# A change to a kernel

A Trainium2 kernel in raw Bass for eight cores. Each change is traced through the code before it is run; then its result is given, and at the end why.

## The inputs

From the reference program:

~~~python
kernel_name = 'mk_vit_tower_cls_d1_tok_img768_r4_4e0fca'
~~~

The reference program's inputs, by name, type and shape, before any split over the cores:

~~~text
x: float32 [64, 224, 224, 3]
cls_tok: float32 [1, 1, 192]
L0_tok_W: float32 [192, 768]
L0_tok_b: float32 [192]
L0_tok_cls_token: float32 [1, 1, 192]
L0_tok_pos_embed: float32 [1, 197, 192]
L0_attn_W_attn: float32 [192, 576]
L0_attn_b_attn: float32 [576]
L0_attn_W_proj: float32 [192, 192]
L0_attn_b_proj: float32 [192]
L0_ffn_phi: float32 [64, 16, 192]
L0_ffn_ln_g: float32 [64, 192]
L0_ffn_ln_b: float32 [64, 192]
L0_ffn_w1: float32 [64, 192, 384]
L0_ffn_b1: float32 [64, 384]
L0_ffn_w2: float32 [64, 384, 192]
L0_ffn_b2: float32 [64, 192]
~~~

## The kernel

This version passes the check below. Parts that the changes do not touch are left out, as marked.

~~~python
from contextlib import ExitStack
import concourse.bass as bass
from concourse import mybir
F32 = mybir.dt.float32
F32R = mybir.dt.float32r
ALU = mybir.AluOpType
ACT = mybir.ActivationFunctionType
AX = mybir.AxisListType
def vit_tower(
    nc: bass.Bass,
    xT_in: bass.AP,
    WT_in: bass.AP,
# ... lines 13 to 25 left out
):
    B, _, KC, TOK = xT_in.shape
    EMB = WT_in.shape[2]
    TT = TOK // 2
# ... lines 30 to 32 left out
    HG = 4
    GROUPS = HEADS // HG
    FC = 96
    NX = 2 * w12_in.shape[0]
    SJ = phiT_in.shape[2]
    SLOTS = 128 * SJ
    NPX = SLOTS // NX
# ... lines 40 to 52 left out
    REST = EMB - 128
    YW = EMB + 1
    GE = NX // SJ
    GX = 2 * GE
    WIDE = 3 * HID
    DEN_BLOCKS = (-(-2 * TOK // 32), -(-TOK // 32))
# ... lines 59 to 61 left out
    with ctx:
        def sb(name, shape, dtype=F32):
            return ctx.enter_context(nc.sbuf_tensor(name, shape, dtype))
        def sbp(phase, name, shape, dtype=F32):
            return phase.enter_context(nc.sbuf_tensor(name, shape, dtype))
        def sem(name):
            return ctx.enter_context(nc.semaphore(name))
        def wait_past(eng, signal, value):
            if value > 0:
                eng.wait_ge(signal, value)
        ctx.enter_context(nc.allow_non_contiguous_dma(reason="rows of a token's features or of a patch"))
        ct_d = nc.dram_tensor("combine_scratch", (B, 128, SJ * TOK), F32, kind="Internal").ap()
        ps = ctx.enter_context(nc.psum_tensor("ps", [128, 8, 512], F32))
        ident = sb("ident", [128, 128])
        minus_half = sb("minus_half", [128, 32])
# ... lines 77 to 83 left out
        h2_all = sb("h2_all", [TT, B, 2, EMB])
# ... lines 85 to 88 left out
        Td_all = [sb(f"Td{u}", [128, SJ, TOK]) for u in range(2)]
# ... lines 90 to 93 left out
        phase_a = ExitStack()
# ... lines 95 to 100 left out
        qk_twice = sbp(phase_a, "qk_twice", [128, 2, GROUPS, TOK])
        q_high = sbp(phase_a, "q_high", [128, GROUPS, TOK], F32R)
        xn1T = sbp(phase_a, "xn1T", [FC + 1, 2, TOK])
        bproj = sbp(phase_a, "bproj", [LOADED, EMB])
        mask = sbp(phase_a, "mask", [TT, CAUS])
        qT = sbp(phase_a, "qT", [128, GROUPS, TOK], F32R)
        k_high = sbp(phase_a, "k_high", [128, GROUPS, TOK], F32R)
        k_rest = sbp(phase_a, "k_rest", [128, GROUPS, TOK], F32R)
        S = sbp(phase_a, "S", [TT, HEADS, CAUS])
        vaug = sbp(phase_a, "vaug", [TT, 2, HEADS, 2 * HS])
# ... lines 111 to 120 stand in the diff
        mv1 = sbp(phase_a, "mv1", [TT, 2, 2])
        ve1 = sbp(phase_a, "ve1", [TT, 2])
        rs1 = sbp(phase_a, "rs1", [TT, 2])
        onT = sbp(phase_a, "onT", [128, GROUPS, TOK])
        st2 = sbp(phase_a, "st2", [TT, 2, 6])
        mv2 = sbp(phase_a, "mv2", [TT, 2, 2])
# ... lines 127 to 135 stand in the diff
        turned = [sbp(phase_a, f"turned{part}", [128, 2, blocks, 32]) for part, blocks in enumerate(DEN_BLOCKS)]
        den, rden = [t_[:, 0, :, :] for t_ in turned], [t_[:, 1, :, :] for t_ in turned]
        tok_four = turned[0][:, :, :, :].rearrange("p u b c -> p (u b c)")[:, 0:SJ // 2 * TOK].rearrange(
            "p (j t) -> p j t", j=SJ // 2)
# ... lines 140 to 142 left out
        def Td(i):
            return Td_all[i % 2]
        def xn2(i):
            return xn2_all[:, 2 * (i % 2):2 * (i % 2) + 2, :]
# ... lines 147 to 152 left out
        phi_loaded = sem("phi_loaded")
# ... lines 154 to 160 left out
        ps_set = sem("ps_set")
# ... lines 162 to 164 left out
        phisq_ready = sem("phisq_ready")
        phisum_ready = sem("phisum_ready")
# ... lines 167 to 173 stand in the diff
            eng.dma_start(xT, xT_in[i]).then_inc(x_loaded, 16)
        def load_w(eng, p):
# ... lines 176 to 178 left out
        def setup_sp(sp):
            for c in range(CHUNKS):
# ... lines 181 to 187 stand in the diff
            for c in range(CHUNKS):
                act.dma_start(WT[:, chunk(c), :], WT_in[:, chunk(c), :]).then_inc(first_loaded[c], 16)
# ... lines 190 to 192 left out
            for dst, src in ((gT, gT_in), (bT, bT_in), (b1T, b1T_in)):
                act.dma_start(dst[:, :, :], src).then_inc(cols_loaded, 16)
        def setup_pool(pool):
            pool.memset(ident[:, :], 0.0).then_inc(pool_set, 1)
            pool.memset(minus_half[:, :], -0.5).then_inc(pool_set, 1)
# ... lines 198 to 201 left out
            pool.affine_select(out=ident[:, :], in_=ident[:, :], compare_op=ALU.not_equal, fill=1.0,
# ... lines 203 to 206 left out
                                   pattern=[[-1, TT]], channel_multiplier=1).then_inc(mask_set, 1)
        def setup_phi_pool(pool):
# ... lines 209 to 215 stand in the diff
            dve.memset(vaug[:, :, :, :], 1.0)
            dve.memset(xn1T[FC:FC + 1, 0, :], 1.0)
            dve.memset(xn2_all[:, :, EMB:], 1.0).then_inc(dve_set, 1)
            dve.wait_ge(ident_set, 1)
            dve.tensor_reduce(parity[:, :], ident[:, :].rearrange("p (s u r) -> p s u r", s=4, u=2)[:, :, 1, :],
# ... lines 221 to 232 stand in the diff
                dve.tensor_reduce(phisum[:, c, :], phisq[:, c, :, :].rearrange("f j (p n) -> f p j n", p=NPX),
                                  AX.XY, ALU.add).then_inc(phisum_ready, 1)
            dve.wait_ge(phisum_ready, 2)
            dve.tensor_scalar(phisum[:, :, :], phisum[:, :, :], EPS_NORM, None, ALU.add).then_inc(phieps_ready, 1)
# ... lines 237 to 244 stand in the diff
        hb_ready = sem("hb_ready")
        st1_ready = sem("st1_ready")
# ... lines 247 to 276 left out
        ve2_ready = sem("ve2_ready")
        rs2_ready = sem("rs2_ready")
# ... lines 279 to 284 stand in the diff
        tfour_ready = sem("tfour_ready")
        ttwo_ready = sem("ttwo_ready")
# ... lines 287 to 308 left out
        LAST_TURN_BANK = (5, 0, 1, 2)
        def seg(bank, width=TOK):
# ... lines 311 to 322 left out
        class pe_att:
            @staticmethod
            def first_embed(pe):
                pe.wait_ge(ps_set, 1)
                for c in range(CHUNKS):
                    pe.wait_ge(first_loaded[c], 32)
                    ks = chunk(c)
                    for t in range(2):
                        for k in range(ks.start, ks.stop):
                            mm = pe.matmul(ps[0:TT, 4 + t, 0:EMB], xT[:, k, t * TT:(t + 1) * TT], WT[:, k, :],
                                           start=(k == 0), stop=(k == KC - 1))
                mm.then_inc(Z_ready, 1)
            @staticmethod
            def embed(pe, i, t):
# ... lines 337 to 342 left out
                for k in range(KC):
                    mm = pe.matmul(ps[0:TT, embed_bank(i), t * EMB:(t + 1) * EMB], xT[:, k, t * TT:(t + 1) * TT],
                                   WT[:, k, :], start=(k == 0), stop=(k == KC - 1))
                if t == 1:
                    mm.then_inc(Z_ready, 1)
            @staticmethod
            def turn(pe, i, src, bank, ready, done):
                if i == 0:
                    pe.wait_ge(ident_set, 1)
                pe.wait_ge(ready, i + 1)
                for t in range(2):
                    for c in range(2):
                        mm = pe.transpose(ps[0:FC, bank, c * TOK + t * TT:c * TOK + (t + 1) * TT],
# ... lines 356 to 361 stand in the diff
                        pe.wait_ge(wqk_loaded, 16)
                    pe.wait_ge(xn1T_copied, i + 1)
                    wait_past(pe, v_copied, i)
                o = ps[:, 4 + j // 2, (j % 2) * TOK:(j % 2 + 1) * TOK]
                for c in range(2):
                    n = FC + 1 - c
                    mm = pe.matmul(o, wqk[0:n, c, j, :], xn1T[0:n, c, :], start=(c == 0), stop=(c == 1))
                mm.then_inc(qk_ready, 1)
            @staticmethod
            def v(pe, i):
                if i == 0:
                    pe.wait_ge(wv_loaded, 16)
                for t in range(2):
                    for c in range(2):
                        n = FC + 1 - c
                        mm = pe.matmul(ps[0:TT, 4, t * EMB:(t + 1) * EMB], xn1T[0:n, c, t * TT:(t + 1) * TT],
                                       wv[0:n, c, :], start=(c == 0), stop=(c == 1))
                mm.then_inc(v_ready, 1)
            @staticmethod
            def scores(pe, i, j):
# ... lines 382 to 389 left out
                for lo, n, qs in ((0, TE, slice(0, TT)), (TE, TOK, slice(TT, TOK))):
                    for k, keys in enumerate((k_high, k_rest)):
                        for g in range(HG):
                            head = slice(32 * g, 32 * (g + 1))
                            mm = pe.matmul(ps[0:TT, g, lo:lo + n], qT[head, j, qs], keys[head, j, 0:n],
                                           start=(k == 0), stop=(k == 1))
                mm.then_inc(S_ready, 1)
            @staticmethod
            def probs_turn(pe, i, j):
# ... lines 399 to 403 left out
                for c in range(3):
                    for g in range(HG):
                        mm = pe.transpose(ps[0:TT, c, g * TT:(g + 1) * TT],
                                          S[:, HG * j + g, c * TT:(c + 1) * TT], ident[0:TT, 0:TT])
                mm.then_inc(PT_ready, 1)
            @staticmethod
            def weigh(pe, i, part, embedded):
# ... lines 411 to 417 left out
                for j in ((0, 1), (2,))[part]:
# ... lines 419 to 422 left out
                    for g in range(HG):
                        mm = pe.matmul(o[32 * g:32 * (g + 1), 1, :], vaug[:, 1, HG * j + g, :], PT[:, 2, HG * j + g, :],
                                       start=False, stop=True)
                mm.then_inc(O_ready, 1)
            @staticmethod
            def proj(pe, i):
# ... lines 429 to 431 left out
                for t in range(2):
                    for j in range(GROUPS):
                        mm = pe.matmul(ps[0:TT, proj_bank(i), t * EMB:(t + 1) * EMB], onT[:, j, t * TT:(t + 1) * TT],
                                       wproj[:, j, :], start=(j == 0), stop=(j == GROUPS - 1))
                mm.then_inc(proj_ready, 1)
        class act_att:
            @staticmethod
            def turn(act, i, dst, bank, ready, done):
# ... lines 440 to 445 stand in the diff
                    act.wait_ge(rest_sign_ready, 1)
                act.wait_ge(qk_spread, i + 1)
                wait_past(act, S_ready, i * GROUPS)
                act.activation(q_high[:, :, :], qk_twice[:, 0, :, :], ACT.Copy, scale=rest_sign[:, 0:1]
                               ).then_inc(q_high_ready, 1)
                act.activation(k_high[:, :, :], qk_twice[:, 1, :, :], ACT.Copy).then_inc(k_high_ready, 1)
            @staticmethod
            def v(act, i):
# ... lines 454 to 457 left out
                act.activation(vaug[:, :, :, 0:HS],
                               ps[0:TT, 4, 0:2 * EMB].rearrange("p (t n r) -> p t n r", t=2, r=HS),
                               ACT.Copy).then_inc(v_copied, 1)
# ... lines 461 to 469 left out
            def probs_turn(act, i, j):
# ... lines 471 to 473 left out
                act.activation(PT[:, :, HG * j:HG * (j + 1), :].rearrange("p c g t -> p c (g t)"),
                               ps[0:TT, 0:3, 0:HG * TT],
                               ACT.Copy).then_inc(PT_copied, 1)
# ... lines 477 to 486 left out
        class dve_att:
            @staticmethod
            def embed(dve, i):
# ... lines 490 to 496 left out
                dve.tensor_tensor(h[:, :, :], z, posb[0:TT, :, :], ALU.add).then_inc(h_ready, 1)
                layernorm_stats(dve, i, h, st1, mv1, h_ready, st1_ready, mv1_ready)
            @staticmethod
            def norm1(dve, i):
# ... lines 501 to 519 left out
            def k(dve, i):
                wait_past(dve, S_ready, i * GROUPS)
                dve.wait_ge(q_high_ready, i + 1)
                dve.scalar_tensor_tensor(out=qT[:, :, :], in0=qk_twice[:, 0, :, :], scalar=parity[:, 0:1],
                                         in1=q_high[:, :, :], op0=ALU.mult, op1=ALU.add).then_inc(q_split, 1)
# ... lines 525 to 528 left out
            def softmax(dve, i, j):
# ... lines 530 to 535 left out
                dve.scalar_tensor_tensor(out=s[:, :, 0:TT],
                                         in0=ps[0:TT, 0:HG, 0:TT],
                                         scalar=-SCALE, in1=mask[:, 0:TT].unsqueeze(1).broadcast_to([TT, HG, TT]),
                                         op0=ALU.mult, op1=ALU.add).then_inc(S_masked, 1)
                dve.scalar_tensor_tensor(out=s[:, :, TT:],
                                         in0=ps[0:TT, 0:HG, TE:TE + TOK],
                                         scalar=-SCALE, in1=mask[:, TT:].unsqueeze(1).broadcast_to([TT, HG, TOK]),
                                         op0=ALU.mult, op1=ALU.add).then_inc(S_masked, 1)
# ... lines 544 to 549 left out
            def weigh(dve, i, part):
                js = (slice(0, 2), slice(2, 3))[part]
                n = 2 * i + part + 1
                bank, blocks, width = weigh_bank(i, 2 * part), DEN_BLOCKS[part], (js.stop - js.start) * TOK
# ... lines 554 to 567 left out
                dve.tensor_tensor(onT[:, js, :].rearrange("p j t -> p (j t)"), ps[:, bank, 0:width],
                                  rden[part][:, :, :].rearrange("p b c -> p (b c)")[:, 0:width],
                                  ALU.mult).then_inc(onT_ready, 1)
            @staticmethod
            def resid(dve, i):
                dve.wait_ge(proj_ready, i + 1)
                dve.wait_ge(hb_ready, i + 1)
                dve.tensor_tensor(h2_all[:, i, :, :],
                                  ps[0:TT, proj_bank(i), 0:2 * EMB].rearrange("p (t e) -> p t e", t=2),
                                  hb[:, :, :], ALU.add).then_inc(h2_ready, 1)
                layernorm_stats(dve, i, h2_all[:, i, :, :], st2, mv2, h2_ready, st2_ready, mv2_ready)
            @staticmethod
# ... lines 580 to 589 stand in the diff
            pool.wait_ge(ve_ready, i + 1)
            wait_past(pool, reader, i)
            pool.tensor_tensor(rs[:, :], ve[:, :], minus_half[0:TT, 0:2], ALU.pow).then_inc(rs_ready, 1)
        def logits_bank(i, k):
            return k if i == B - 1 else (6, 7, 5, 3)[k]
        def tokmax_bank(i):
            return 7 if i == B - 1 else 4 if i == B - 2 else 5
        class pe_moe:
            @staticmethod
            def logits(pe, i, k):
# ... lines 600 to 614 stand in the diff
                pe.wait_ge(tpart_ready, i + 1)
                if i < LAST:
                    pe.wait_ge(E_ready, 2 * i + 1)
                for t in range(2):
                    mm = pe.transpose(ps[0:TT, tokmax_bank(i), t * 128:(t + 1) * 128], tok_part[:, t * TT:(t + 1) * TT],
                                      ident[:, :])
                mm.then_inc(tpartT_ready, 1)
            @staticmethod
            def tokmax_spread(pe, i):
                pe.wait_ge(tdiag_ready, i + 1)
                for t in range(2):
                    mm = pe.matmul(ps[:, tokmax_bank(i), 256 + t * TT:256 + (t + 1) * TT], ones[:, :], tok_diag[:, t, :],
                                   start=True, stop=True)
                mm.then_inc(tbc_ready, 1)
            @staticmethod
            def shifted_turn(pe, i, embedded):
# ... lines 631 to 634 left out
                for t in range(2):
                    for j in range(SJ):
                        mm = pe.transpose(ps[0:TT, 4 + 2 * t + j // 4, (j % 4) * 128:(j % 4 + 1) * 128],
                                          Td(i)[:, j, t * TT:(t + 1) * TT], ident[:, :])
                    mm.then_inc(TdT_ready, 1)
            @staticmethod
            def last_turn(pe, k):
                pe.wait_ge(Td_last_ready, k + 1)
                for t in range(2):
                    for u in range(2):
                        mm = pe.transpose(ps[0:TT, LAST_TURN_BANK[k], (2 * t + u) * 128:(2 * t + u + 1) * 128],
                                          Td(LAST)[:, 2 * k + u, t * TT:(t + 1) * TT], ident[:, :])
                mm.then_inc(TdT_last_ready, 1)
            @staticmethod
            def dispatch(pe, i, k):
# ... lines 650 to 653 left out
                if k >= 2 or i == LAST:
                    pe.wait_ge(xs_ready, i * 4 + k - 1)
# ... lines 656 to 662 stand in the diff
            @staticmethod
            def logits(act, i, k):
                act.wait_ge(LT_ready, i * 4 + k + 1)
# ... lines 666 to 668 left out
                act.activation(LT(i)[:, 2 * k:2 * k + 2, :], seg(logits_bank(i, k)), ACT.Copy).then_inc(LT_copied, 1)
            @staticmethod
            def spread(act, i):
                act.wait_ge(tbc_ready, i + 1)
                wait_past(act, U_ready, i)
                act.activation(tok_bc[:, :], ps[:, tokmax_bank(i), 256:256 + TOK], ACT.Copy).then_inc(tbc_copied, 1)
# ... lines 675 to 678 left out
            @staticmethod
            def dispatch(act, i):
# ... lines 681 to 693 stand in the diff
            def rows(act, i, k):
                act.wait_ge(rz_ready, i * 4 + k + 1)
                o = seg(6 + k % 2, EMB + 1)
                for u in range(2):
# ... lines 698 to 700 left out
                    x_ = act.activation(xs[:, j, :], o[:, u, 0:EMB], ACT.Copy, scale=rz[:, j:j + 1])
                x_.then_inc(xs_ready, 1)
        SLOT_PARTS = (slice(0, SJ // 2), slice(SJ // 2, 3 * SJ // 4), slice(3 * SJ // 4, SJ))
        class dve_moe:
            @staticmethod
            def slotmax(dve, i, part):
                js = SLOT_PARTS[part]
                dve.wait_ge(LT_copied, i * 4 + 2 + part)
                dve.tensor_reduce(slot_max[:, js], LT(i)[:, js, :], AX.X, ALU.max).then_inc(smax_ready, 1)
            @staticmethod
            def shift(dve, i, part):
# ... lines 712 to 715 left out
                dve.tensor_tensor(Td(i)[:, js, :], LT(i)[:, js, :],
                                  slot_max[:, js].unsqueeze(2).broadcast_to([128, js.stop - js.start, TOK]),
                                  ALU.subtract).then_inc(Td_ready, 1)
            @staticmethod
            def last_shift(dve, k):
                js = slice(2 * k, 2 * k + 2)
                dve.wait_ge(LT_copied, LAST * 4 + k + 1)
                dve.tensor_reduce(slot_max[:, js], LT(LAST)[:, js, :], AX.X, ALU.max).then_inc(smax_last_ready, 1)
# ... lines 724 to 726 left out
                dve.tensor_tensor(Td(LAST)[:, js, :], LT(LAST)[:, js, :],
                                  slot_max[:, js].unsqueeze(2).broadcast_to([128, 2, TOK]),
                                  ALU.subtract).then_inc(Td_last_ready, 1)
            @staticmethod
            def tokpart(dve, i):
# ... lines 732 to 746 left out
            def tokmax(dve, i):
                dve.wait_ge(tpartT_ready, i + 1)
                dve.tensor_reduce(tok_max[:, :], ps[0:TT, tokmax_bank(i), 0:256].rearrange("p (t n) -> p t n", t=2), AX.X,
                                  ALU.max).then_inc(tmax_ready, 1)
                dve.wait_ge(tmax_ready, i + 1)
                for t in range(2):
                    d = dve.tensor_scalar(tok_diag[:, t, :], ident[0:TT, 0:TT], tok_max[:, t:t + 1], None,
                                          ALU.mult)
                d.then_inc(tdiag_ready, 1)
            @staticmethod
            def dispatch(dve, i, k):
# ... lines 758 to 769 stand in the diff
        ACT_EARLY = ["e.turn1", "e.squares", "e.qk"]
# ... lines 771 to 777 stand in the diff
                   "m.l3", "a.p2", "a.w0", "a.w1", "m.dturn", "m.x0", "m.x1", "a.proj", "m.x2", "m.x3", "z.turn2",
                   "z.l0", "z.l1", "m.tokmax", "z.d0", "z.l2", "z.x0", "z.d1", "m.spread", "z.l3", "z.x1", "z.d2",
                   "z.d3", "z.x2"]
# ... lines 781 to 789 stand in the diff
                        (0, "a.w1"): (7, 4), (0, "a.proj"): (0, 7)}
        def run_pe(pe, i, parts, order=PE_ORDER):
            for s in order:
# ... lines 793 to 798 left out
                if i == -1 and s == "e.turn1":
                    pe_att.first_embed(pe)
                    pe.wait_ge(ps_set, 2)
                if (i, s) in FILLED_EARLY:
                    bank, times = FILLED_EARLY[i, s]
# ... lines 804 to 815 left out
                elif s == "a.v":
                    pe_att.v(pe, i)
                elif s in ("a.s0", "a.s1", "a.s2"):
                    pe_att.scores(pe, i, int(s[3]))
                elif s in ("a.p0", "a.p1", "a.p2"):
                    pe_att.probs_turn(pe, i, int(s[3]))
                elif s in ("a.w0", "a.w1"):
                    pe_att.weigh(pe, i, int(s[3]), min(i + 2, B))
                elif s == "a.proj":
                    pe_att.proj(pe, i)
# ... lines 826 to 832 stand in the diff
                    pe_moe.tokmax_turn(pe, i - 1)
                elif s == "m.spread":
# ... lines 835 to 841 left out
        def run_act(act, i, parts, order=ACT_ORDER):
            for s in order:
# ... lines 844 to 846 left out
                    run_act(act, i - 1, "m", ["m" + s[1:]])
                if s[0] not in parts:
# ... lines 849 to 854 stand in the diff
                    wait_past(act, v_ready, i + 1)
                    act_att.turn(act, i + 1, xn1T, 5, xn1T_ready, xn1T_copied)
                elif s == "e.qk":
                    act_att.qk(act, i + 1)
                elif s == "e.v":
                    act_att.v(act, i + 1)
                elif s in ("a.s0", "a.s1", "a.s2"):
                    act_att.probs(act, i, int(s[3]))
                elif s in ("a.p0", "a.p1", "a.p2"):
# ... lines 864 to 870 stand in the diff
                    act_moe.spread(act, i - 1)
                elif s[:3] == "m.x":
# ... lines 873 to 879 left out
        def run_dve(dve, i, parts, order=DVE_ORDER):
            for s in order:
# ... lines 882 to 893 left out
                elif s == "e.norm1":
                    dve_att.norm1(dve, i + 1)
                elif s in ("e.spread0", "e.spread1"):
                    dve_att.spread(dve, i + 1, int(s[8]))
                elif s == "e.k":
                    dve_att.k(dve, i + 1)
                elif s in ("a.s0", "a.s1", "a.s2"):
                    dve_att.softmax(dve, i, int(s[3]))
                elif s in ("a.weigh0", "a.weigh1"):
                    dve_att.weigh(dve, i, int(s[7]))
                elif s == "a.proj":
# ... lines 905 to 910 stand in the diff
                    dve_moe.tokpart(dve, i - 1)
                elif s == "m.tokmax":
                    dve_moe.tokmax(dve, i - 1)
                elif s in ("m.c0", "m.c1", "m.c2", "m.c3"):
                    dve_moe.last_shift(dve, int(s[3]))
                elif s in ("m.shift1", "m.shift2"):
# ... lines 917 to 919 left out
        def pool_combine(pool, i):
# ... lines 921 to 926 left out
            for j in range(0, SJ, 2):
                u_ = pool.tensor_tensor(Td(i)[:, j:j + 2, :], LT(i)[:, j:j + 2, :],
                                        tok_bc[:, :].unsqueeze(1).broadcast_to([128, 2, TOK]),
                                        ALU.subtract)
            u_.then_inc(U_ready, 1)
        def pool_shift(pool, i):
# ... lines 933 to 936 left out
            pool.tensor_tensor(Td(i)[:, js, :], LT(i)[:, js, :],
                               slot_max[:, js].unsqueeze(2).broadcast_to([128, js.stop - js.start, TOK]),
                               ALU.subtract).then_inc(Td_first_ready, 1)
# ... lines 940 to 945 stand in the diff
                    pool_combine(pool, i - 1)
            if "e" in parts:
# ... lines 948 to 950 left out
                pool.tensor_tensor(hb[:, :, :], h[:, :, :],
                                   bproj[0:TT, :].unsqueeze(1).broadcast_to([TT, 2, EMB]),
                                   ALU.add).then_inc(hb_ready, 1)
            if "a" in parts:
                pool_rstd(pool, i, mv2, ve2, rs2, mv2_ready, ve2_ready, rs2_ready, xn2_ready)
# ... lines 956 to 963 left out
        def all_turns(eng, run, orders=((), (), ()), setup_phi=None):
# ... lines 965 to 1031 left out
        class pe_expert:
            @staticmethod
            def turn(pe, p):
                pe.wait_ge(ehn_ready, 2 * (p + 1))
                wait_past(pe, ehT_ready, p - 1)
                e = 2 * p % GX
                for c in range(3):
                    mm = pe.transpose(ps[:, turn_bank(p), c * 128:(c + 1) * 128],
                                      ein[2 * p // GX][:, e * EMB + c * 128:e * EMB + (c + 1) * 128], ident[:, :])
                mm.then_inc(eh_turned, 1)
# ... lines 1042 to 1047 left out
            def hidden_wide(pe, p, first):
                w, x = ew1[p % NW], ehT[p % NT]
                for u in range(2):
                    for m in range(HC):
                        mm = pe.matmul(ps[:, hidden_bank(p, u), m * 128:(m + 1) * 128],
                                       w[:, 2 * u, m * 128:(m + 1) * 128], x[:, 2 * u, :],
                                       start=(first and m == 0), stop=(not first and m == HC - 1))
                if not first:
                    mm.then_inc(H_ready, 1)
            @staticmethod
            def hidden_halves(pe, p, first):
                w, x = ew1[p % NW], ehT[p % NT]
                for m in range(HC):
                    for u in range(2):
                        half = slice(u * REST, (u + 1) * REST)
                        mm = pe.matmul(ps[:, hidden_bank(p, u), m * 128:(m + 1) * 128],
                                       w[half, 1, m * 128:(m + 1) * 128], x[half, 1, :],
                                       start=(first and m == 0), stop=(not first and m == HC - 1))
                if not first:
                    mm.then_inc(H_ready, 1)
            @staticmethod
            def outputs(pe, p):
# ... lines 1070 to 1075 left out
                for u in range(2):
                    for c in range(HC):
                        mm = pe.matmul(ps[:, out_bank(p), u * EMB:(u + 1) * EMB], hid[p % 2][:, u, c, :],
                                       ew2[p % NW][:, u, c, :], start=(c == 0), stop=(c == HC - 1))
                mm.then_inc(Y_ready, 1)
# ... lines 1081 to 1090 left out
        class dve_expert:
# ... lines 1092 to 1104 left out
            def norm(dve, n):
                dve.wait_ge(ers_ready, next(g for g, ns in enumerate(BATCHES) if n in ns) + 1)
                dve.tensor_scalar(rows(n), rows(n), emv[:, n, 0:1], ers[:, n:n + 1], ALU.subtract,
                                  ALU.mult).then_inc(ehn_ready, 1)
# ... lines 1109 to 1133 left out
            def bias(dve, j):
                if j % 2 == 0:
                    for u in range(NY):
                        dve.wait_ge(ys_moved[u], (j // 2 + 1) * (GE // NY) * 16)
# ... lines 1138 to 1140 left out
                dve.tensor_tensor(y, y, b2q[:, j, :].unsqueeze(1).broadcast_to([128, B, EMB]), ALU.add).then_inc(biased, 1)
        def pool_rstd_rows(pool, g):
            ns = slice(BATCHES[g].start, BATCHES[g].stop)
            pool.wait_ge(emv_ready, g + 1)
            pool.tensor_tensor(eve[:, ns], emv[:, ns, 1], eps_ln[:, 0:len(BATCHES[g])], ALU.add).then_inc(eve_ready, 1)
            pool.wait_ge(eve_ready, g + 1)
            pool.tensor_tensor(ers[:, ns], eve[:, ns], minus_half[:, 0:len(BATCHES[g])], ALU.pow).then_inc(ers_ready, 1)
        def combine_pe(pe, n, i, js):
            for t in range(2):
                for j in js:
                    if t == 0:
                        pe.wait_ge(biased, j + 1)
                    mm = pe.matmul(ps[0:TT, combine_bank(n) + t, 0:YW], CT_all[i][:, j, t * TT:(t + 1) * TT],
                                   cys[j // 2][:, i, j % 2, :], start=(j == 0), stop=(j == SJ - 1))
            if js.stop == SJ:
                mm.then_inc(comb_ready, 1)
# ... lines 1157 to 1339 left out
HALF = 96
ROWS = 128
LOADED = 112
def lay_out(inputs):
# ... lines 1344 to 1348 left out
    emb = inputs['L0_tok_W'].shape[0]
    experts, npx, _ = inputs['L0_ffn_phi'].shape
    hid = inputs['L0_ffn_w1'].shape[2]
    per_group = ROWS // npx
    groups = experts // per_group
# ... lines 1354 to 1366 left out
        return in_full(np.concatenate([w, np.concatenate([first, np.zeros_like(first)], axis=1)], axis=0))
    def in_full(a):
        return np.pad(a, [(0, LOADED - a.shape[0])] + [(0, 0)] * (a.ndim - 1))
    pos = np.pad(np.asarray(inputs['L0_tok_pos_embed'])[0], ((1, 0), (0, 0)))
    tok = np.concatenate([np.asarray(inputs['cls_tok'])[0], np.asarray(inputs['L0_tok_cls_token'])[0],
                          np.tile(np.asarray(inputs['L0_tok_b'])[None, :], (side * side, 1))], axis=0)
    by_half = [in_full(a.reshape(2, half, emb).transpose(1, 0, 2)) for a in (pos, tok)]
    wp = np.asarray(inputs['L0_attn_W_proj']).reshape(3, 4, emb // 12, emb)
    wp = np.pad(wp, ((0, 0), (0, 0), (0, ROWS // 4 - emb // 12), (0, 0))).reshape(3, ROWS, emb).transpose(1, 0, 2)
    bqk = np.asarray(inputs['L0_attn_b_attn'])[blocks]
    bv = np.asarray(inputs['L0_attn_b_attn'])[2 * emb:]
# ... lines 1378 to 1383 stand in the diff
        'tok': by_half[1],
        'Wqk': with_bias(columns(wa[:, blocks].T, HALF), bqk).reshape(LOADED, emb // HALF, 3, ROWS),
# ... lines 1386 to 1394 stand in the diff
        'b1T': columns(inputs['L0_ffn_b1'], ROWS),
        'b2': np.tile(b2.reshape(per_group, groups, emb), (npx, 1, 1)),
    }
    per = images // CORES
    xs = [np.ascontiguousarray(xT[c * per:(c + 1) * per]) for c in range(CORES)]
    return xs, {k: np.ascontiguousarray(v) for k, v in shared.items()}
def kernel(**inputs):
    import numpy as np
# ... lines 1403 to 1407 left out
    emb = shared['WT'].shape[2]
# ... lines 1409 to 1417 left out
~~~

## The check

Each version is built for the chip and then run in the instruction-level simulator with its race detector on. The run must end, and the outputs must be finite and agree with the reference within bounds. A version can fail by a data race, a semaphore race, a deadlock, NaN or inf, wrong values, a read of memory that it has not written, or a refusal by the build. The simulator fills memory that was never written with NaN and refuses most reads of bytes that still belong to an earlier tile. The race detector takes semaphore waits and drains, with what follows from them, as order. Queue order serves between TensorE's matmuls and transposes, except in the row-tile case below; on another engine it does not order a compute instruction's write after an earlier compute instruction's read, whatever the distance. It also counts as data races, when nothing orders them, two engines on one PSUM bank and 32-partition quadrant, reads included; two matmuls from different row tiles of one tiling mode into one bank and quadrant; and two Pool instructions in which different Q7 cores both read or both write the same 16 partitions, the cores being counted from each operand's start partition. A wait on an engine's compute instruction covers its earlier compute instructions. Most reads of SBUF or PSUM bytes last written under another tensor's name are refused, padding included.

## Change 1, to the kernel above

~~~diff
--- before.py
+++ after.py
@@ -111,10 +111,14 @@
         PT = sbp(phase_a, "PT", [TT, 3, HEADS, TT])
         wproj = sbp(phase_a, "wproj", [128, GROUPS, EMB])
         mn = sbp(phase_a, "mn", [TT, 2, HEADS])
-        phiT = sbp(phase_a, "phiT", [FC, 2, SJ, 128])
+        phiT = sbp(phase_a, "phiT", [128, SJ, 128])
+        phi_high = sbp(phase_a, "phi_high", [128, SJ, 128], F32R)
+        phi_rest = sbp(phase_a, "phi_rest", [128, SJ, 128], F32R)
+        half_sign = sbp(phase_a, "half_sign", [128, 1])
+        upper = sbp(phase_a, "upper", [128, 1])
         rest_sign = sbp(phase_a, "rest_sign", [128, 1])
-        phisum = sbp(phase_a, "phisum", [FC, 2, NPX])
-        phirs = sbp(phase_a, "phirs", [FC, 2, NPX])
+        phisum = sbp(phase_a, "phisum", [128, 2, NPX])
+        phirs = sbp(phase_a, "phirs", [128, 2, NPX])
         parity = sbp(phase_a, "parity", [128, 1])
         hb = sbp(phase_a, "hb", [TT, 2, EMB])
         st1 = sbp(phase_a, "st1", [TT, 2, 6])
@@ -127,9 +131,12 @@
         ve2 = sbp(phase_a, "ve2", [TT, 2])
         rs2 = sbp(phase_a, "rs2", [TT, 2])
         xn2_all = sbp(phase_a, "xn2", [TT, 4, EMB + 1])
-        xn2T = sbp(phase_a, "xn2T", [FC, 2, TOK])
+        xn2_last = sbp(phase_a, "xn2_last", [TT, 2, 2, REST])
+        xn2T = sbp(phase_a, "xn2T", [128, TOK])
+        xn2_high = sbp(phase_a, "xn2_high", [128, TOK], F32R)
+        xn2_rest = sbp(phase_a, "xn2_rest", [128, TOK], F32R)
         slot_max = sbp(phase_a, "slot_max", [128, SJ])
-        E = sbp(phase_a, "E", [TT, 2, SLOTS])
+        E = sbp(phase_a, "E", [128, 2, SLOTS])
         rz = sbp(phase_a, "rz", [128, SJ])
         xT = wbuf[0][:, 0:KC * TOK].rearrange("p (k t) -> p k t", k=KC)
         WT = wbuf[0][:, KC * TOK:KC * (TOK + EMB)].rearrange("p (k e) -> p k e", k=KC)
@@ -167,7 +174,13 @@
         phieps_ready = sem("phieps_ready")
         phirs_ready = sem("phirs_ready")
         phin_ready = sem("phin_ready")
-        phisq = E[0:FC, :, :].rearrange("p c (j q) -> p c j q", j=SJ)
+        phi_high_ready = sem("phi_high_ready")
+        phi_split = sem("phi_split")
+        upper_ready = sem("upper_ready")
+        half_sign_ready = sem("half_sign_ready")
+        phisq = E[:, :, :].rearrange("p c (j q) -> p c j q", j=SJ)
+        phi_twice = Td_all[0][:, :, :].rearrange("p j t -> p (j t)")[:, 0:SLOTS].rearrange("p (j q) -> p j q", j=SJ)
+        phi_parts = (phiT[:, :, :], phi_twice)
         posadd = xn1[:, :, :]
         def load_x(eng, i):
             eng.wait_ge(Z_ready, i)
@@ -181,7 +194,8 @@
                 sp.dma_start(xT[:, chunk(c), :], xT_in[0, :, chunk(c), :]).then_inc(first_loaded[c], 16)
             sp.dma_start(posb[:, :, :], pos_in).then_inc(pos_loaded, 16)
             sp.dma_start(wqk[:, :, :, :], Wqk_in).then_inc(wqk_loaded, 16)
-            sp.dma_start(phiT[:, :, :, :], phiT_in).then_inc(phi_loaded, 16)
+            for c in range(2):
+                sp.dma_start(phi_parts[c], phiT_in[:, c, :, :]).then_inc(phi_loaded, 16)
             sp.dma_start(wproj[:, :, :], W_proj).then_inc(wproj_loaded, 16)
             load_x(sp, 1)
         def setup_act(act):
@@ -209,7 +223,7 @@
             pool.wait_ge(phieps_ready, 1)
             pool.tensor_tensor(phirs[:, :, :].rearrange("f c p -> f (c p)"),
                                phisum[:, :, :].rearrange("f c p -> f (c p)"),
-                               minus_half[0:FC, :], ALU.pow).then_inc(phirs_ready, 1)
+                               minus_half[:, :], ALU.pow).then_inc(phirs_ready, 1)
         def setup_dve(dve):
             dve.memset(ps[:, 0:5, 192:512], 1.0).then_inc(ps_set, 1)
             dve.memset(ps[:, 6:8, 192:448], 1.0).then_inc(ps_set, 1)
@@ -221,12 +235,21 @@
                               AX.XY, ALU.add).then_inc(parity_ready, 1)
             dve.wait_ge(parity_ready, 1)
             dve.tensor_scalar(rest_sign[:, :], parity[:, :], -2.0, 1.0, ALU.mult, ALU.add).then_inc(rest_sign_ready, 1)
+            dve.tensor_reduce(upper[:, :], ident[:, 64:128], AX.X, ALU.add).then_inc(upper_ready, 1)
+            dve.wait_ge(upper_ready, 1)
+            dve.tensor_scalar(half_sign[:, :], upper[:, :], -2.0, 1.0, ALU.mult, ALU.add).then_inc(half_sign_ready, 1)
             dve.wait_ge(pos_loaded, 32)
             dve.tensor_tensor(posb[0:TT, :, :], posb[0:TT, :, :], posadd[0:TT, :, :], ALU.add).then_inc(posb_ready, 1)
         def setup_norms_act(act):
-            act.wait_ge(phi_loaded, 16)
+            act.wait_ge(phi_loaded, 32)
             for c in range(2):
-                act.activation(phisq[:, c, :, :], phiT[:, c, :, :], ACT.Square).then_inc(phisq_ready, 1)
+                act.activation(phisq[:, c, :, :], phi_parts[c], ACT.Square).then_inc(phisq_ready, 1)
+        def setup_phi_act(act):
+            act.wait_ge(phin_ready, 2)
+            act.activation(phi_high[:, :, :], phi_twice, ACT.Copy).then_inc(phi_high_ready, 1)
+        def setup_phi_rest(pool):
+            pool.wait_ge(phi_high_ready, 1)
+            pool.tensor_tensor(phi_rest[:, :, :], phi_twice, phi_high[:, :, :], ALU.subtract).then_inc(phi_split, 1)
         def setup_norms_dve(dve):
             dve.wait_ge(phisq_ready, 2)
             for c in range(2):
@@ -237,8 +260,8 @@
         def setup_phi_dve(dve):
             dve.wait_ge(phirs_ready, 1)
             for c in range(2):
-                v_ = phiT[:, c, :, :].rearrange("f j (p n) -> f j p n", p=NPX)
-                dve.tensor_tensor(v_, v_, phirs[:, c, :].unsqueeze(1).unsqueeze(3).broadcast_to([FC, SJ, NPX, GE]),
+                v_ = phi_parts[c].rearrange("f j (p n) -> f j p n", p=NPX)
+                dve.tensor_tensor(v_, v_, phirs[:, c, :].unsqueeze(1).unsqueeze(3).broadcast_to([128, SJ, NPX, GE]),
                                   ALU.mult).then_inc(phin_ready, 1)
         Z_ready = sem("Z_ready")
         h_ready = sem("h_ready")
@@ -279,6 +302,8 @@
         xn2_ready = sem("xn2_ready")
         xn2T_ready = sem("xn2T_ready")
         xn2T_copied = sem("xn2T_copied")
+        xn2_high_ready = sem("xn2_high_ready")
+        xn2_split = sem("xn2_split")
         LT_ready = sem("LT_ready")
         LT_copied = sem("LT_copied")
         smax_ready = sem("smax_ready")
@@ -356,6 +381,14 @@
                                           src[0:TT, t, c * FC:(c + 1) * FC], ident[0:TT, 0:TT])
                 mm.then_inc(done, 1)
             @staticmethod
+            def turn2(pe, i, bank):
+                pe.wait_ge(xn2_ready, i + 1)
+                for t in range(2):
+                    for c in range(2):
+                        src = xn2(i)[:, t, 0:128] if c == 0 else xn2_last[:, t, :, :].rearrange("p u f -> p (u f)")
+                        mm = pe.transpose(ps[:, bank, c * TOK + t * TT:c * TOK + (t + 1) * TT], src, ident[0:TT, 0:TT])
+                mm.then_inc(xn2T_ready, 1)
+            @staticmethod
             def qk(pe, i, j):
                 if j == 0:
                     if i == 0:
@@ -440,6 +473,14 @@
                 act.wait_ge(ready, i + 1)
                 act.activation(dst[0:FC, :, :], ps[0:FC, bank, 0:2 * TOK].rearrange("p (c t) -> p c t", c=2),
                                ACT.Copy).then_inc(done, 1)
+            @staticmethod
+            def turn2(act, i, bank):
+                if i == 0:
+                    act.wait_ge(half_sign_ready, 1)
+                act.wait_ge(xn2T_ready, i + 1)
+                act.activation(xn2_high[:, :], ps[:, bank, TOK:2 * TOK], ACT.Copy, scale=half_sign[:, 0:1]
+                               ).then_inc(xn2_high_ready, 1)
+                act.activation(xn2T[:, :], ps[:, bank, 0:TOK], ACT.Copy).then_inc(xn2T_copied, 1)
             @staticmethod
             def qk(act, i):
                 if i == 0:
@@ -580,10 +621,21 @@
             def norm2(dve, i):
                 dve.wait_ge(rs2_ready, i + 1)
                 wait_past(dve, Xs_ready, (i - 1) * 4)
+                wait_past(dve, xn2T_ready, i)
+                for t in range(2):
+                    dve.tensor_scalar(xn2_last[:, t, :, :], h2_all[:, i, t, 128:].unsqueeze(1).broadcast_to([TT, 2, REST]),
+                                      mv2[:, t, 0:1], rs2[:, t:t + 1], ALU.subtract, ALU.mult)
                 for t in range(2):
                     s_ = dve.tensor_scalar(xn2(i)[:, t, 0:EMB], h2_all[:, i, t, :], mv2[:, t, 0:1], rs2[:, t:t + 1],
                                            ALU.subtract, ALU.mult)
                 s_.then_inc(xn2_ready, 1)
+            @staticmethod
+            def rest2(dve, i):
+                wait_past(dve, LT_ready, i * 4)
+                dve.wait_ge(xn2_high_ready, i + 1)
+                dve.wait_ge(xn2T_copied, i + 1)
+                dve.scalar_tensor_tensor(out=xn2_rest[:, :], in0=ps[:, 5, TOK:2 * TOK], scalar=upper[:, 0:1],
+                                         in1=xn2_high[:, :], op0=ALU.mult, op1=ALU.add).then_inc(xn2_split, 1)
         def pool_rstd(pool, i, mv, ve, rs, mv_ready, ve_ready, rs_ready, reader):
             pool.wait_ge(mv_ready, i + 1)
             pool.tensor_tensor(ve[:, :], mv[:, :, 1], eps_ln[0:TT, 0:2], ALU.add).then_inc(ve_ready, 1)
@@ -600,15 +652,18 @@
                 if k == 0:
                     if i == 0:
                         pe.wait_ge(phin_ready, 2)
+                        pe.wait_ge(phi_split, 1)
                     pe.wait_ge(xn2T_copied, i + 1)
+                    pe.wait_ge(xn2_split, i + 1)
                     if i < B - 1:
                         wait_past(pe, xs_ready, i * 4)
                 if k == 3 and i < LAST:
                     pe.wait_ge(S_masked, (i + 2) * GROUPS * 2)
                 for j in (2 * k, 2 * k + 1):
-                    for c in range(2):
-                        mm = pe.matmul(ps[:, logits_bank(i, k), (j % 2) * TOK:(j % 2 + 1) * TOK], phiT[:, c, j, :],
-                                       xn2T[:, c, :], start=(c == 0), stop=(c == 1))
+                    o = ps[:, logits_bank(i, k), (j % 2) * TOK:(j % 2 + 1) * TOK]
+                    pe.matmul(o, phiT[:, j, :], xn2T[:, :], start=True, stop=False)
+                    pe.matmul(o, phi_high[:, j, :], xn2_rest[:, :], start=False, stop=False)
+                    mm = pe.matmul(o, phi_rest[:, j, :], xn2_rest[:, :], start=False, stop=True)
                 mm.then_inc(LT_ready, 1)
             @staticmethod
             def tokmax_turn(pe, i):
@@ -656,7 +711,7 @@
                 for j in (2 * k, 2 * k + 1):
                     for t in range(2):
                         mm = pe.matmul(ps[:, 6 + k % 2, (j % 2) * (EMB + 1):(j % 2 + 1) * (EMB + 1)],
-                                       E[:, t, j * 128:(j + 1) * 128], xn2(i)[:, t, :],
+                                       E[0:TT, t, j * 128:(j + 1) * 128], xn2(i)[:, t, :],
                                        start=(t == 0), stop=(t == 1))
                 mm.then_inc(Xs_ready, 1)
         class act_moe:
@@ -681,13 +736,13 @@
                 wait_past(act, Xs_ready, i * 4)
                 for t in range(2):
                     act.wait_ge(TdT_ready, 2 * i + t + 1)
-                    act.activation(E[:, t, :], ps[0:TT, 4 + 2 * t:6 + 2 * t, :].rearrange("p k n -> p (k n)"),
+                    act.activation(E[0:TT, t, :], ps[0:TT, 4 + 2 * t:6 + 2 * t, :].rearrange("p k n -> p (k n)"),
                                    ACT.Exp).then_inc(E_ready, 1)
             @staticmethod
             def last_dispatch(act, k):
                 act.wait_ge(TdT_last_ready, k + 1)
                 act.wait_ge(Xs_ready, LAST * 4)
-                act.activation(E[:, :, 2 * k * 128:2 * (k + 1) * 128],
+                act.activation(E[0:TT, :, 2 * k * 128:2 * (k + 1) * 128],
                                ps[0:TT, LAST_TURN_BANK[k], :].rearrange("p (t n) -> p t n", t=2),
                                ACT.Exp).then_inc(E_last_ready, 1)
             @staticmethod
@@ -758,12 +813,12 @@
                 n = i * 4 + k + 1
                 dve.wait_ge(Xs_ready, n)
                 dve.reciprocal(rz[:, 2 * k:2 * k + 2], seg(6 + k % 2, EMB + 1)[:, :, EMB]).then_inc(rz_ready, 1)
-        PE_ORDER = ["a.s0", "a.v", "n.x3", "a.s1", "e.embed0", "e.embed1", "m.turn2", "a.s2", "m.l0", "m.l1", "m.l2",
+        PE_ORDER = ["a.s0", "a.v", "n.x3", "a.s1", "e.embed0", "m.turn2", "e.embed1", "a.s2", "m.l0", "m.l1", "m.l2",
                     "a.p0", "e.turn1", "m.l3", "e.q0", "e.q1", "e.q2", "a.p1", "m.dturn", "a.w0", "a.p2", "m.tokmax",
                     "m.x0", "a.w1", "m.x1", "m.spread", "a.proj", "m.x2"]
         ACT_ORDER = ["a.s0", "m.turn2", "a.s1", "m.l0", "m.l1", "m.l2", "a.p0", "e.turn1", "m.l3", "a.s2", "a.p1",
                      "m.dturn", "a.p2", "e.qk", "m.spread", "m.x0", "m.x1", "m.x2", "e.v", "m.combine", "m.x3"]
-        DVE_ORDER = ["a.s0", "n.x3", "a.s1", "m.norm2", "e.embed", "a.s2", "e.norm1", "m.slot0", "m.slot1", "m.shift1",
+        DVE_ORDER = ["a.s0", "n.x3", "m.norm2", "a.s1", "m.rest2", "e.embed", "a.s2", "e.norm1", "m.slot0", "m.slot1", "m.shift1",
                      "m.slot2", "m.shift2", "e.spread0", "e.spread1", "m.tokpart", "a.weigh0", "m.tokmax", "a.weigh1",
                      "m.x0", "e.k", "a.proj", "m.x1", "m.x2"]
         PE_EARLY = ["e.turn1", "e.q0", "e.q1", "e.q2"]
@@ -771,7 +826,7 @@
         DVE_EARLY = ["e.embed", "e.norm1", "e.spread0", "e.spread1", "e.squares", "e.k"]
         PE_FIRST = ["e.embed0", "e.embed1", "a.s0", "a.v", "a.s1", "a.s2", "a.p0", "e.turn1", "a.p1", "e.q0", "e.q1",
                     "a.w0", "e.q2", "a.p2", "a.w1", "a.proj"]
-        ACT_FIRST = ["a.s0", "a.s1", "a.p0", "a.v", "e.turn1", "a.p1", "a.s2", "a.p2", "e.qk", "e.v"]
+        ACT_FIRST = ["a.s0", "a.s1", "a.p0", "a.v", "e.turn1", "a.p1", "a.s2", "a.p2", "e.qk", "e.phi", "e.v"]
         DVE_FIRST = ["e.embed", "a.s0", "a.s1", "a.s2", "e.norm1", "e.phi", "a.weigh0", "e.spread0", "e.spread1",
                      "a.weigh1", "e.k", "a.proj"]
         PE_LAST = ["a.s0", "a.v", "n.x3", "a.s1", "m.turn2", "a.s2", "m.l0", "a.p0", "m.l1", "a.p1", "m.l2",
@@ -781,9 +836,9 @@
         ACT_LAST = ["a.s0", "m.turn2", "a.s1", "m.l0", "a.p0", "a.s2", "m.l1", "a.p1",
                     "m.l2", "m.l3", "a.p2", "m.dturn", "m.x0", "m.x1", "m.x2", "z.turn2", "m.x3", "z.l0", "z.l1",
                     "z.d0", "z.l2", "z.x0", "z.d1", "m.spread", "z.l3", "z.x1", "z.d2", "z.d3", "z.x2", "z.x3"]
-        DVE_LAST = ["a.s0", "n.x3", "m.norm2", "a.s1", "a.s2", "m.slot0", "m.slot1", "m.shift1", "m.slot2",
+        DVE_LAST = ["a.s0", "n.x3", "m.norm2", "a.s1", "m.rest2", "a.s2", "m.slot0", "m.slot1", "m.shift1", "m.slot2",
                     "m.shift2", "a.weigh0", "a.weigh1", "m.x0", "m.x1", "a.proj", "m.x2", "z.norm2", "m.x3",
-                    "m.tokpart", "z.c0", "z.c1", "m.tokmax", "z.c2", "z.x0", "z.c3", "z.x1"]
+                    "z.rest2", "m.tokpart", "z.c0", "z.c1", "m.tokmax", "z.c2", "z.x0", "z.c3", "z.x1"]
         FILLED = {"m.turn2": 2, "a.s2": 3, "m.l0": 5}
         FILLED_EARLY = {(-1, "e.turn1"): (7, 12), (-1, "e.q0"): (7, 4), (0, "e.embed0"): (7, 3), (0, "a.s1"): (7, 5),
                         (0, "a.s2"): (7, 8), (0, "a.p0"): (7, 8), (0, "e.turn1"): (7, 4), (0, "a.p2"): (7, 3),
@@ -826,7 +881,7 @@
                 elif s == "m.turn2":
                     if i < B:
                         wait_past(pe, tbc_copied, i - 1)
-                    pe_att.turn(pe, i - 1, xn2(i - 1), 5, xn2_ready, xn2T_ready)
+                    pe_att.turn2(pe, i - 1, 5)
                 elif s[:3] == "m.l":
                     pe_moe.logits(pe, i - 1, int(s[3]))
                 elif s == "m.tokmax":
@@ -849,6 +904,8 @@
                     continue
                 if s == "e.squares":
                     setup_norms_act(act)
+                elif s == "e.phi":
+                    setup_phi_act(act)
                 elif s == "a.v":
                     act_att.v(act, i)
                 elif s == "e.turn1":
@@ -864,7 +921,7 @@
                     act_att.probs_turn(act, i, int(s[3]))
                 elif s == "m.turn2":
                     wait_past(act, LT_ready, (i - 1) * 4)
-                    act_att.turn(act, i - 1, xn2T, 5, xn2T_ready, xn2T_copied)
+                    act_att.turn2(act, i - 1, 5)
                 elif s[:3] == "m.l":
                     act_moe.logits(act, i - 1, int(s[3]))
                 elif s == "m.spread":
@@ -905,6 +962,8 @@
                     dve_att.resid(dve, i)
                 elif s == "m.norm2":
                     dve_att.norm2(dve, i - 1)
+                elif s == "m.rest2":
+                    dve_att.rest2(dve, i - 1)
                 elif s in ("m.slot0", "m.slot1", "m.slot2"):
                     dve_moe.slotmax(dve, i - 1, int(s[6]))
                 elif s == "m.tokpart":
@@ -940,6 +999,8 @@
         def run_pool(pool, i, parts):
             if "e" in parts:
                 pool_rstd(pool, i + 1, mv1, ve1, rs1, mv1_ready, ve1_ready, rs1_ready, xn1_ready)
+            if i == 0:
+                setup_phi_rest(pool)
             if "m" in parts:
                 pool_shift(pool, i - 1)
                 if i < LAST:
@@ -1378,6 +1439,8 @@
     w1 = np.asarray(inputs['L0_ffn_w1']).reshape(-1, 3, ROWS, hid).transpose(0, 2, 1, 3)
     w2 = np.asarray(inputs['L0_ffn_w2']).reshape(experts // 2, 2, hid // ROWS, ROWS, emb).transpose(0, 3, 1, 2, 4)
     b2 = np.asarray(inputs['L0_ffn_b2']).reshape(groups // 2, per_group, 2, emb).transpose(1, 0, 2, 3)
+    phi = np.asarray(inputs['L0_ffn_phi']).reshape(groups // 2, per_group, 2, npx, emb)
+    phi = phi.transpose(4, 0, 2, 3, 1).reshape(emb, groups, ROWS)
     shared = {
         'WT': columns(inputs['L0_tok_W'], ROWS),
         'pos': by_half[0],
@@ -1386,9 +1449,7 @@
         'Wv': with_bias(columns(wa[:, 2 * emb:].T, HALF), bv),
         'W_proj': wp,
         'b_proj': in_full(np.tile(np.asarray(inputs['L0_attn_b_proj'])[None, :], (half, 1))),
-        'phiT': np.asarray(inputs['L0_ffn_phi']).reshape(groups // 2, per_group, 2, npx, emb // HALF, HALF
-                                                         ).transpose(5, 4, 0, 2, 3, 1).reshape(
-                                                             HALF, emb // HALF, groups, ROWS),
+        'phiT': np.stack([phi[:ROWS], np.concatenate([phi[ROWS:], phi[ROWS:]], axis=0)], axis=1),
         'gT': np.asarray(inputs['L0_ffn_ln_g']).reshape(-1, 3, ROWS).transpose(2, 1, 0),
         'bT': np.asarray(inputs['L0_ffn_ln_b']).reshape(-1, 3, ROWS).transpose(2, 1, 0),
         'w12': np.concatenate([w1.reshape(experts // 2, ROWS, -1), w2.reshape(experts // 2, ROWS, -1)], axis=2),
~~~

### Trace

**Step 1. The hunks, in order.**
- Buffers: `phiT` goes from [96,2,SJ,128] to [128,SJ,128]. New are `phi_high`, `phi_rest` (F32R), `half_sign`, `upper`. `phisum` and `phirs` grow to 128 rows.
- New `xn2_last`, `xn2_high`, `xn2_rest`; `xn2T` becomes [128,TOK]; `E` becomes 128 rows.
- New semaphores for phi and the signs; `phi_twice` is a view of `Td_all[0]`; `phisq` views all of `E`.
- Two phi DMAs, `phi_loaded` to 32.
- `minus_half[:, :]` in the pow.
- `upper` and `half_sign` in `setup_dve`; `setup_phi_act`, `setup_phi_rest`.
- `setup_phi_dve` on 128 rows.
- `xn2_high_ready`, `xn2_split`.
- PE and ACT `turn2` (bank 5), DVE `norm2` and `rest2`.
- Logits become three matmuls per j.
- `E[0:TT...]` slices.
- Orders: PE `m.turn2` before `e.embed1`; DVE `m.norm2` before `a.s1`, then `m.rest2`; ACT `e.phi`; `z.rest2`.
- Pool calls `setup_phi_rest` at i == 0; the host layout of `phiT` changes.

**Step 2. Shapes.** EMB is 2·96 = 192, so REST = 64. `TdT` uses `4 + 2 * t + j // 4`, so SJ = 8 and SLOTS = 1024. `minus_half` has 32 columns against 2·NPX, so NPX = 16 and GE = 8. The host gives phi[:128] and twice phi[128:192], stacked on axis 1: [128,2,8,128], and `phiT_in.shape[2]` is still 8. The transpose (4,0,2,3,1) keeps the old column order of group pair, parity, npx, per_group. `phi_twice` takes 1024 of 8·TOK elements, which needs TOK ≥ 128. The host builds side² + 2 tokens, and LOADED = 112 rows must hold TT; a side of 14 gives TOK = 198, TT = 99, and 1584 elements. The view fits.

**Step 3. Is the split arithmetic right?** `upper` sums `ident[:, 64:128]`: 0 below partition 64 and 1 from 64. `half_sign` is +1, then −1. `xn2_high` = round(x·half_sign). `rest2` gives x·upper + `xn2_high`: the rounded x in the lower half, x − rounded x in the upper. With phi's last 64 features in both halves, `phi_high` times `xn2_rest` sums to ph·x, and `phi_rest` adds (phi − ph)·x. The first matmul covers features 0 to 127 in F32. The total is the full dot product. start is True only on the first and both F32R matmuls use F32R on both sides, all into one region of 2·198 fp32 columns at most. The second j's start clears bits only after the first j's group has ended.

**Step 4. Norms.** `phisq[:, c, :, :]` is [128,8,128] and `phi_parts[c]` matches. The reduce is per partition, so the duplicate rows get equal norms. `act.wait_ge(phi_loaded, 32)` takes both DMAs in full. All 128 rows of `phisq`, `phisum`, `phirs` and `minus_half` are written before they are read.

**Step 5. `phi_twice` against Td(0).** Could a shift overwrite it while ACT or Pool still reads? Pool's `phi_rest` waits `phi_high_ready`, then raises `phi_split`; PE's first logits wait `phi_split`. The DVE first writes Td(0) in `shift`; its waits are in left-out lines, but the data read is LT(0), which comes from `LT_copied`, behind `LT_ready`. `pool_shift` likewise reads LT(0), and `slot_max` derived from it. Both are later than `phi_split`. The name is the same tensor, so no foreign-bytes refusal. Other aliases of `Td_all[0]` are not among the printed lines.

**Step 6. Does Pool block in a cycle at i = 0?** Pool: rstd(1), then `phi_high_ready`. ACT gets there after `e.qk`, which needs `qk_spread` for 1, from DVE spreads after `e.phi`. DVE `e.phi` needs `phirs_ready` from `setup_phi_pool`. That call is in left-out lines of `all_turns`. Were it after run_pool(0), the old kernel would stall too, since rstd2(0) waits for mv2 from `a.proj`, behind `e.phi` on DVE; so it comes earlier. `resid(0)` needs `hb_ready` 1, given in the turn i = −1. `hb(1)` and rs2(0), now delayed, feed nothing that ACT needs before `e.phi`. The cycle does not form.

**Step 7. `norm2` and `turn2`.** For i' = 0, `wait_past(xn2T_ready, 0)` is skipped; for i' = 1 it waits 1, so the transposes of turn 0 have finished reading `xn2_last`. `xn2_ready` rides the last of four DVE instructions and covers the earlier ones. The broadcast [TT,2,64] matches the slice, and the flat source is [TT,128]. The transposes write [128,TT] at c·TOK + t·TT, at most 396 columns. The dropped ident wait was taken by PE at `e.turn1` with i == 0 in `turn`.

**Step 8. Bank 5 with a new reader.** ACT makes two reads; DVE `rest2` waits `xn2_high_ready` and `xn2T_copied`, so ACT and DVE do not meet. The next PE writes there, `m.l2` and then `e.turn1`, follow `m.l0`, which waits `xn2_split`. For LAST the logits use 0..3 and `LAST_TURN_BANK[0]` = 5 follows the first two of them. `e.embed1` now lies between: `embed_bank` is unseen, but bank 5 there would already have been overwritten by the old `m.turn2` before DVE's `e.embed` was required. The turn's own entry is held by `xn2_ready` and `tbc_copied`. The filler bank for "m.turn2" is in left-out lines.

**Step 9. Reuse of the split buffers.** ACT waits `LT_ready` (i−1)·4 before `xn2_high`; that implies `xn2_split`, so `rest2`'s read is over. `rest2` waits `LT_ready` i·4 before it rewrites `xn2_rest`: 0, 4, 8. Its `in0` is the only PSUM input; `in1` is SBUF. `upper` was awaited by DVE in setup, `half_sign` by ACT.

**Step 10. Order of engines.** A middle turn: DVE s0, x3, norm2, s1, rest2. PE: s0, v, x3, s1, embed0, turn2. norm2's `Xs_ready` was already needed by `n.x3`; rs2 comes from Pool's previous turn. ACT: s0, turn2, s1. rest2 needs ACT turn2, which needs PE turn2, which needs norm2. PE s1 needs only the s0 mask. There is no back edge. At the end: PE m.x3, z.turn2, z.l0; ACT z.turn2 before m.x3; DVE z.norm2, m.x3, z.rest2, then tokpart. PE m.x3 needs xs of x1, done earlier. This order also terminates.

**Step 11. Build.** SBUF grows by 4096 (phi), 1024 and about 792 bytes plus small columns, near 6 KiB; the total cannot be formed. The Pool subtract has SBUF operands only and starts at partition 0.

**Step 12. Weighing.** No printed line leads to a fault. The riskiest access is `rest2`'s read of bank 5, closed by `pe.wait_ge(xn2_split, i + 1)` and the two ACT waits. What remains is the space total, the filler bank, and unseen waits around embed. The forecast is a pass.

Verdict before the run: it passes the check (chance of passing: 82 in 100).

### Result

The version passed the check. It also gave the right result on a Trainium2 chip.

## Why change 1 passed

A near version failed with a data race:

~~~text
PsumBankConflict: PSUM bank conflict (core 0): DVE READ(ps) and the earlier Activation READ(ps) both use PSUM bank 5, partitions 0-31, and nothing orders them: the earlier instruction is Activation instruction #57 and engine DVE is only synchronized with Activation instructions through #56.
Prior Instruction I-3535 : ACT Activation out=[dt.float32@xn2T_set:[[198, 128], [1, 198]]] in=[dt.float32@ps_set+2560:[[4096, 128], [1, 198]], 0, 1, 0] func=ActivationFunctionType.Copy  update:S[xn2T_copied]++1
[cut]
~~~

From that version to this one:

~~~diff
--- before.py
+++ after.py
@@ -634,4 +634,5 @@
                 wait_past(dve, LT_ready, i * 4)
                 dve.wait_ge(xn2_high_ready, i + 1)
+                dve.wait_ge(xn2T_copied, i + 1)
                 dve.scalar_tensor_tensor(out=xn2_rest[:, :], in0=ps[:, 5, TOK:2 * TOK], scalar=upper[:, 0:1],
                                          in1=xn2_high[:, :], op0=ALU.mult, op1=ALU.add).then_inc(xn2_split, 1)
~~~

The easiest place to break is bank 5. For `turn2`, ACT reads it twice: columns `TOK:2 * TOK` into `xn2_high`, then columns `0:TOK` into `xn2T`. `rest2` then reads `ps[:, 5, TOK:2 * TOK]` on the DVE. `xn2_high_ready` covers only the first ACT read, and the data `rest2` needs is already there.

The near version stopped at that point. Its message pairs a DVE READ(ps) with Activation instruction #57, the `Copy` into `xn2T_set`, while the DVE is synchronized only "through #56". The input offset 2560 is 5·512, the start of bank 5, with 198 columns. The two reads use different columns. The skill page on PSUM and the message agree that two engines on one bank and quadrant conflict, reads included.

The line that differs, `dve.wait_ge(xn2T_copied, i + 1)`, waits on the second copy, and that wait also covers the earlier one.

The other side is closed by `pe.wait_ge(xn2_split, i + 1)` before the first logits. PE's later writes to bank 5 stand behind it on the queue. It also orders `xn2_rest` before the matmuls that read it. `xn2_last` is held by `wait_past(dve, xn2T_ready, i)`, and `phi_twice` by `phi_split` ahead of the logits that lead to the first write of `Td(0)`.

The trace in hindsight. The forecast was right. Step 8 decided it: it named both ACT reads and both DVE waits, and the second read, `rest2`'s own read and the wait between them are what the near version's message turns on. Recounted: TOK is 198 in the message, so the view of `Td_all[0]` has 8·198 = 1584 elements for 1024; the growth is 4096 + 1024 + 792 = 5912 bytes plus small columns.

Step 5 rested on left-out waits in `shift` and `pool_shift`, step 6 on the unseen place of `setup_phi_pool`, step 8 on the unseen `embed_bank` and filler bank, and step 10 on left-out waits in `scores`. The pass settles these for the checker, with the space total. The correct result on the chip is evidence of its own.

To carry over. When a second engine starts to read a PSUM bank that another engine empties in several instructions, check that its wait covers the last of those accesses, even if they use other columns, and not merely the one that produced its data.
